# Attention phase: the per-head-group loops of TensorE, ScalarE and VectorE unrolled at build time

A Trainium2 kernel in raw Bass, reviewed for correctness before it was run.

## The reference

~~~python
import numpy as np
import jax
import jax.numpy as jnp
def _softmax(x, axis=-1):
    return jax.nn.softmax(x, axis=axis)
def _gelu(x):
    return jax.nn.gelu(x, approximate=True)
def _silu(x):
    return jax.nn.silu(x)
def _sigmoid(x):
    return jax.nn.sigmoid(x)
def _layernorm(x, axis=-1, eps=1e-05):
    m = jnp.mean(x, axis=axis, keepdims=True)
    v = jnp.var(x, axis=axis, keepdims=True)
    return (x - m) / jnp.sqrt(v + eps)
def _scatter_add(tgt, idx, src, axis=0):
    return tgt.at[idx].add(src)
def _segment_sum(src, seg, n):
    return jax.ops.segment_sum(src, seg, n)
kernel_name = 'mk_flamingo_gated_d1_seqx_r8_923132'
def setup_inputs(seed: int=0):
    np.random.seed(seed)
    _w = jnp.asarray
    def _rec_inputs():
        import jax
        import jax.numpy as jnp
        _rk = jax.random.key(seed)
        x = -0.0002928 + 1 * jax.random.normal(jax.random.fold_in(_rk, 1), (32, 64, 512), jnp.float32)
        _lenS = 64 - jax.random.randint(jax.random.fold_in(_rk, 7), (32,), 0, max(1, 64 // 4) + 1, jnp.int32)
        _lenS2 = 64 - jax.random.randint(jax.random.fold_in(_rk, 8), (32,), 0, max(1, 64 // 4) + 1, jnp.int32)
        _ctx_4096P = jax.random.normal(jax.random.fold_in(_rk, 11), (32, 16, 512), jnp.float32)
        _ctx_4096c = jax.random.dirichlet(jax.random.fold_in(_rk, 511), 0.3 * jnp.ones((16,), jnp.float32), (32, 64))
        _ctx_4096t = jnp.einsum('bsk,bkd->bsd', _ctx_4096c, _ctx_4096P)
        _ctx_4096t = _ctx_4096t * jax.lax.rsqrt(jnp.mean(jnp.square(_ctx_4096t)) + 1e-12) * 0.953939
        ctx_4096 = -2.8382e-05 + 0.999851 * (_ctx_4096t + 0.3 * jax.random.normal(jax.random.fold_in(_rk, 611), (32, 64, 512), jnp.float32))
        _validS = jnp.arange(64)[None, :] < _lenS[:, None]
        _validS2 = jnp.arange(64)[None, :] < _lenS2[:, None]
        _causal = jnp.tril(jnp.ones((64, 64), dtype=bool))
        mask_1x1xSxS2_ff0 = jnp.where(jnp.ones((1, 1, 64, 64), dtype=bool), 0.0, -1000000000.0).astype(jnp.float32)
        _g = jax.random.normal(jax.random.fold_in(_rk, 9001), (2, 1), jnp.float32)
        _g = jnp.sign(_g) * jnp.maximum(jnp.abs(_g), 1.0) + (_g == 0) * 1.0
        g_xattn = _g[0]
        g_ffn = _g[1]
        return (x, ctx_4096, mask_1x1xSxS2_ff0, g_xattn, g_ffn)
    x, ctx_4096, mask_1x1xSxS2_ff0, g_xattn, g_ffn = _rec_inputs()
    def _L0_xattn_setup():
        import jax, jax.numpy as jnp
        import numpy as np
        B, Q, K, D = (1, 128, 6404, 512)
        H, KVH, HD = (32, 8, 128)
        GROUPS = H // KVH
        EPS = 1e-05
        def _rmsnorm(x, w):
            xf = x.astype(jnp.float32)
            var = jnp.mean(xf * xf, axis=-1, keepdims=True)
            return (xf * jax.lax.rsqrt(var + EPS)).astype(x.dtype) * w
        key = jax.random.key(seed)
        ks = jax.random.split(key, 8)
        s = 0.02
        return {'hidden_states': jax.random.normal(ks[0], (B, Q, D), jnp.float32), 'cross_attention_states': jax.random.normal(ks[1], (B, K, D), jnp.float32), 'attention_mask': jnp.zeros((B, 1, Q, K), jnp.float32), 'Wq': jax.random.normal(ks[2], (H * HD, D), jnp.float32) * s, 'Wk': jax.random.normal(ks[3], (KVH * HD, D), jnp.float32) * s, 'Wv': jax.random.normal(ks[4], (KVH * HD, D), jnp.float32) * s, 'Wo': jax.random.normal(ks[5], (D, H * HD), jnp.float32) * s, 'q_norm_w': jnp.ones((HD,), jnp.float32), 'k_norm_w': jnp.ones((HD,), jnp.float32)}
    _L0_xattn_all = _L0_xattn_setup()
    _L0_xattn_in = {k: v for k, v in _L0_xattn_all.items() if k in ('Wq', 'Wk', 'Wv', 'Wo', 'q_norm_w', 'k_norm_w')}
    del _L0_xattn_all
    def _L0_ffn_setup():
        import jax, jax.numpy as jnp
        import numpy as np
        HIDDEN = 512
        MOE_INTER = 128
        SHARED_INTER = 512
        NUM_EXPERTS = 16
        TOP_K = 2
        def _moe_forward(x, gate_w, w_gate_up, w_down, shared_w_gate_up, shared_w_down):
            orig_shape = x.shape
            x2 = x.reshape(-1, orig_shape[-1])
            gu_s = x2 @ shared_w_gate_up.T
            g_s, u_s = jnp.split(gu_s, 2, axis=-1)
            shared_out = jax.nn.silu(g_s) * u_s @ shared_w_down.T
            logits = x2 @ gate_w.T
            probs = jax.nn.softmax(logits, axis=-1)
            topk_vals, topk_idx = jax.lax.top_k(probs, TOP_K)
            topk_vals = topk_vals / jnp.sum(topk_vals, axis=-1, keepdims=True)
            combine = jnp.sum(jax.nn.one_hot(topk_idx, NUM_EXPERTS, dtype=x2.dtype) * topk_vals[..., None], axis=1)
            gu = jnp.einsum('th,eih->eti', x2, w_gate_up)
            g, u = jnp.split(gu, 2, axis=-1)
            act = jax.nn.silu(g) * u
            out_e = jnp.einsum('eti,ehi->eth', act, w_down)
            moe_out = jnp.einsum('eth,te->th', out_e, combine)
            return (moe_out + shared_out).reshape(orig_shape)
        key = jax.random.key(seed)
        ks = jax.random.split(key, 6)
        s = 0.02
        hidden_states = jax.random.normal(ks[0], (2, 256, HIDDEN), dtype=jnp.float32)
        gate_w = jax.random.normal(ks[1], (NUM_EXPERTS, HIDDEN), dtype=jnp.float32) * s
        w_gate_up = jax.random.normal(ks[2], (NUM_EXPERTS, 2 * MOE_INTER, HIDDEN), dtype=jnp.float32) * s
        w_down = jax.random.normal(ks[3], (NUM_EXPERTS, HIDDEN, MOE_INTER), dtype=jnp.float32) * s
        shared_w_gate_up = jax.random.normal(ks[4], (2 * SHARED_INTER, HIDDEN), dtype=jnp.float32) * s
        shared_w_down = jax.random.normal(ks[5], (HIDDEN, SHARED_INTER), dtype=jnp.float32) * s
        return {'hidden_states': hidden_states, 'gate_w': gate_w, 'w_gate_up': w_gate_up, 'w_down': w_down, 'shared_w_gate_up': shared_w_gate_up, 'shared_w_down': shared_w_down}
    _L0_ffn_all = _L0_ffn_setup()
    _L0_ffn_in = {k: v for k, v in _L0_ffn_all.items() if k in ('gate_w', 'w_gate_up', 'w_down', 'shared_w_gate_up', 'shared_w_down')}
    del _L0_ffn_all
    return {'x': x, 'ctx_4096': ctx_4096, 'mask_1x1xSxS2_ff0': mask_1x1xSxS2_ff0, 'g_xattn': g_xattn, 'g_ffn': g_ffn, 'L0_xattn_Wq': _L0_xattn_in['Wq'], 'L0_xattn_Wk': _L0_xattn_in['Wk'], 'L0_xattn_Wv': _L0_xattn_in['Wv'], 'L0_xattn_Wo': _L0_xattn_in['Wo'], 'L0_xattn_q_norm_w': _L0_xattn_in['q_norm_w'], 'L0_xattn_k_norm_w': _L0_xattn_in['k_norm_w'], 'L0_ffn_gate_w': _L0_ffn_in['gate_w'], 'L0_ffn_w_gate_up': _L0_ffn_in['w_gate_up'], 'L0_ffn_w_down': _L0_ffn_in['w_down'], 'L0_ffn_shared_w_gate_up': _L0_ffn_in['shared_w_gate_up'], 'L0_ffn_shared_w_down': _L0_ffn_in['shared_w_down']}
def reference(x, ctx_4096, mask_1x1xSxS2_ff0, g_xattn, g_ffn, L0_xattn_Wq, L0_xattn_Wk, L0_xattn_Wv, L0_xattn_Wo, L0_xattn_q_norm_w, L0_xattn_k_norm_w, L0_ffn_gate_w, L0_ffn_w_gate_up, L0_ffn_w_down, L0_ffn_shared_w_gate_up, L0_ffn_shared_w_down):
    import jax
    import jax.numpy as jnp
    def _L0_xattn_ref(hidden_states, cross_attention_states, attention_mask, Wq, Wk, Wv, Wo, q_norm_w, k_norm_w):
        import jax, jax.numpy as jnp
        import numpy as np
        B, Q, K, D = (1, 128, 6404, 512)
        H, KVH, HD = (32, 8, 128)
        GROUPS = H // KVH
        EPS = 1e-05
        def _rmsnorm(x, w):
            xf = x.astype(jnp.float32)
            var = jnp.mean(xf * xf, axis=-1, keepdims=True)
            return (xf * jax.lax.rsqrt(var + EPS)).astype(x.dtype) * w
        bsz, q_len, _ = hidden_states.shape
        kv_len = cross_attention_states.shape[1]
        q = (hidden_states @ Wq.T).reshape(bsz, q_len, H, HD).transpose(0, 2, 1, 3)
        k = (cross_attention_states @ Wk.T).reshape(bsz, kv_len, KVH, HD).transpose(0, 2, 1, 3)
        v = (cross_attention_states @ Wv.T).reshape(bsz, kv_len, KVH, HD).transpose(0, 2, 1, 3)
        q = _rmsnorm(q, q_norm_w)
        k = jnp.repeat(k, GROUPS, axis=1)
        v = jnp.repeat(v, GROUPS, axis=1)
        k = _rmsnorm(k, k_norm_w)
        scale = 1.0 / np.sqrt(HD)
        scores = jnp.einsum('bhqd,bhkd->bhqk', q, k) * scale
        scores = scores + attention_mask[:, :, :, :kv_len]
        probs = jax.nn.softmax(scores.astype(jnp.float32), axis=-1).astype(q.dtype)
        out = jnp.einsum('bhqk,bhkd->bhqd', probs, v)
        out = out.transpose(0, 2, 1, 3).reshape(bsz, q_len, H * HD)
        return out @ Wo.T
    def _L0_ffn_ref(hidden_states, gate_w, w_gate_up, w_down, shared_w_gate_up, shared_w_down):
        import jax, jax.numpy as jnp
        import numpy as np
        HIDDEN = 512
        MOE_INTER = 128
        SHARED_INTER = 512
        NUM_EXPERTS = 16
        TOP_K = 2
        def _moe_forward(x, gate_w, w_gate_up, w_down, shared_w_gate_up, shared_w_down):
            orig_shape = x.shape
            x2 = x.reshape(-1, orig_shape[-1])
            gu_s = x2 @ shared_w_gate_up.T
            g_s, u_s = jnp.split(gu_s, 2, axis=-1)
            shared_out = jax.nn.silu(g_s) * u_s @ shared_w_down.T
            logits = x2 @ gate_w.T
            probs = jax.nn.softmax(logits, axis=-1)
            topk_vals, topk_idx = jax.lax.top_k(probs, TOP_K)
            topk_vals = topk_vals / jnp.sum(topk_vals, axis=-1, keepdims=True)
            combine = jnp.sum(jax.nn.one_hot(topk_idx, NUM_EXPERTS, dtype=x2.dtype) * topk_vals[..., None], axis=1)
            gu = jnp.einsum('th,eih->eti', x2, w_gate_up)
            g, u = jnp.split(gu, 2, axis=-1)
            act = jax.nn.silu(g) * u
            out_e = jnp.einsum('eti,ehi->eth', act, w_down)
            moe_out = jnp.einsum('eth,te->th', out_e, combine)
            return (moe_out + shared_out).reshape(orig_shape)
        return _moe_forward(hidden_states, gate_w, w_gate_up, w_down, shared_w_gate_up, shared_w_down)
    x = x + jnp.tanh(g_xattn[0]) * _L0_xattn_ref(_layernorm(x, axis=-1), ctx_4096, mask_1x1xSxS2_ff0, L0_xattn_Wq, L0_xattn_Wk, L0_xattn_Wv, L0_xattn_Wo, L0_xattn_q_norm_w, L0_xattn_k_norm_w)
    x = x + jnp.tanh(g_ffn[0]) * _L0_ffn_ref(_layernorm(x, axis=-1), L0_ffn_gate_w, L0_ffn_w_gate_up, L0_ffn_w_down, L0_ffn_shared_w_gate_up, L0_ffn_shared_w_down)
    return x
_drawn_inputs = setup_inputs
def setup_inputs(seed=0):
    import zlib
    import numpy as np
    out = dict(_drawn_inputs(seed))
    spreads = {'L0_xattn_q_norm_w': (1.0, 0.6), 'L0_xattn_k_norm_w': (1.0, 0.6)}
    factors = {'L0_ffn_gate_w': 3.747, 'L0_ffn_w_gate_up': 3.513, 'L0_ffn_w_down': 3.511}
    for name, (base, spread) in spreads.items():
        noise = np.random.default_rng([zlib.crc32(name.encode()), seed]).standard_normal(out[name].shape)
        drawn = base * np.exp(spread * noise) if base else spread * noise
        out[name] = jnp.asarray(drawn.astype(out[name].dtype))
    for name, factor in factors.items():
        out[name] = (out[name] * factor).astype(out[name].dtype)
    return out
~~~

## The kernel before

This version passed the check below.

Parts that the change does not touch are left out, as marked.

~~~python
from contextlib import ExitStack
import numpy as np
import concourse.bass as bass
from concourse import mybir
F32 = mybir.dt.float32
F32R = mybir.dt.float32r
BF16 = mybir.dt.bfloat16
I32 = mybir.dt.int32
U32 = mybir.dt.uint32
ALU = mybir.AluOpType
ACT = mybir.ActivationFunctionType
AX = mybir.AxisListType.X
P = 128
B, S, D = 32, 64, 512
T = B * S
KD = D // P
H, KVH, HD = 32, 8, 128
HG = H // KVH
NT = T // P
CT = 2 * P
NC = T // CT
CB = CT // S
STEPS = KVH * NC
BY_DMA = (4, STEPS - NC)
TURNED = (3, STEPS - NC)
E, EI = 16, 128
SI = 512
NB = (2 * T + E * (P - 1)) // P
PAIRS = (NB - 3) // 2
YT = 8
EPS = 1e-5
LN2_GROUPS = ((0, 4), (4, 8), (8, 14), (14, 16))
PLACE = (2, 1, 3, 0)
KV_PIECES = ((0, 512), (512, 1024), (1024, 1536), (1536, 2048), (2048, 3072), (3072, 4096), (4096, 5120), (5120, 6144),
             (6144, 8192))
WARM = 62
def build(nc, x, ctxT, wk, wv, w_att, w_shd, mask, g_x, g_f, q_w, k_w, gate, w_gu, w_dn, out):
    kbuf = nc.dram_tensor("kbuf", [KVH, NC // 2, 4, P, P], F32, kind="Internal").ap()
    pbuf = nc.dram_tensor("pbuf", [P, 4, P], F32, kind="Internal").ap()
    vbuf = nc.dram_tensor("vbuf", [STEPS, P, CT], F32, kind="Internal").ap()
    h2buf = nc.dram_tensor("h2buf", [T, D], F32, kind="Internal").ap()
    ybuf = nc.dram_tensor("ybuf", [2 * T + 2 * P, D], F32, kind="Internal").ap()
# ... lines 43 to 48 left out
    with ExitStack() as ctx:
        def sb(name, shape, dt=F32, stack=ctx):
            return stack.enter_context(nc.sbuf_tensor(name, shape, dt))
        def sem(name):
            return ctx.enter_context(nc.semaphore(name))
# ... lines 54 to 71 left out
        accf = acc[:].rearrange("p n d -> p (n d)")
        with ExitStack() as a:
            hT = sb("hT", [P, NC, 2, KD, CT], F32R, a)
        with ExitStack() as a:
            act_hl = sb("act_hl", [P, 4, 4, 2, 512], F32R, a)
        with ExitStack() as a:
            sb("below_h2_first", [P, 4096], F32, a)
            h2_first = sb("h2_first", [P, 4, D], F32, a)
        wgu = sb("wgu", [P, E, KD * 2 * EI])
        with ExitStack() as a:
            W = [[sb(f"w{p}{'hl'[q]}", [P, 4096], F32R, a) for q in range(2)] for p in range(2)]
        with ExitStack() as a:
            xgT = [sb(f"xgT{q}", [P, KD, P], F32, a) for q in range(2)]
            sge = sb("sge", [P, EI], F32, a)
# ... lines 86 to 88 left out
            dn_hi = sb("dn_hi", [P, 2048], F32R, a)
            with ExitStack() as b:
                dn_raw = sb("dn_raw", [P, 2048], F32, b)
            dn_lo = sb("dn_lo", [P, 2048], F32R, a)
            act_first = sb("act_first", [P, 2, 512], F32R, a)
        with ExitStack() as a:
            sb("shared_gate_up", [P, 2 * 4096], F32, a)
            act_raw = sb("act_raw", [P, 4, 2048], F32, a)
        with ExitStack() as a:
            sb("below_lgT", [P, 2 * 4096], F32, a)
            lgT = sb("lgT", [3 * E, T], F32, a)
        wpad = sb("wpad", [P, 4 * 4096])
        with ExitStack() as a:
            craw = sb("craw", [P, KD, CT], F32, a)
            c_hi = [sb(f"c_hi{q}", [P, KD, CT], F32R, a) for q in range(2)]
# ... lines 104 to 116 left out
            rs1 = sb("rs1", [P, 1], F32, a)
        with ExitStack() as a:
            qs = sb("qs", [P, 2, 2 * CB, S], F32, a)
            sq = sb("sq", [P, 2, 2 * CB, S], F32, a)
# ... lines 121 to 138 left out
            rc = sb("rc", [P, 8], F32, a)
        with ExitStack() as a:
            h2 = [sb(f"h2{q}", [P, D], F32, a) for q in range(4)]
            ohr = sb("ohr", [P, 2, NT, P], BF16, a)
        with ExitStack() as a:
            sb("below_ohb", [P, 3 * T], F32, a)
            ohb = sb("ohb", [P, 2, NT, 2, NB], BF16, a)
# ... lines 146 to 148 left out
            ebt = sb("ebt", [1, NB, E], BF16, a)
        with ExitStack() as a:
            y = [sb(f"y{q}", [P, 2, D], F32, a) for q in range(YT)]
        wdn = sb("wdn", [P, E, D])
# ... lines 153 to 172 left out
        graw = sb("graw", [P, KD * E])
        with ExitStack() as a:
            g_hl = sb("g_hl", [P, KD, P], F32R, a)
            sqT = sb("sqT", [P, 16, 32], F32, a)
        with ExitStack() as a:
            sb("below_sst", [P, KD * P], F32, a)
            sst = sb("sst", [P, 8, 32], F32, a)
        with ExitStack() as a:
            xg01 = [sb(f"xg{q}", [P, D], F32, a) for q in range(2)]
        ra = sb("ra", [P, NT, E])
        rb = sb("rb", [P, NT, E])
        oh1 = sb("oh1", [P, NT, E])
        oh2 = sb("oh2", [P, NT, E])
        with ExitStack() as a:
            pbT = sb("pbT", [P, 4, 4, 32], F32, a)
            pt_raw = sb("pt_raw", [P, 4, 4, 32], F32, a)
# ... lines 189 to 196 left out
        PS = [ctx.enter_context(nc.psum_tensor(f"ps{q}", [P, 512], F32)) for q in range(8)]
# ... lines 198 to 249 left out
        def pT_before(i, d):
            if not isinstance(i, int):
                return d + 2
            if BY_DMA[0] <= i < BY_DMA[1]:
                return i // 2 + 2
            return i if i < BY_DMA[0] else i - (BY_DMA[1] - BY_DMA[0]) // 2
        def turned(j):
            return not isinstance(j, int) or TURNED[0] <= j < TURNED[1]
        def h2_tile(n):
            return h2_first[:, n, :] if n < 4 else h2[n % 4][:]
        def group_of(n):
            return 1 + sum(n >= n1 for n0, n1 in LN2_GROUPS)
        def h2_ready(n):
            if n < 4:
                return h2_act, n + 1
            return (h2_done, 1 + (n - 5) // 2) if n % 2 else (h2_act, 5 + (n - 4) // 2)
        @block.sync
        def _(sp):
# ... lines 268 to 352 left out
            for d in range(BY_DMA[0] // 2):
                for odd in range(2):
                    next_loads(d, odd)
            with sp.Fori(0, (BY_DMA[1] - BY_DMA[0]) // 2) as k:
                next_loads(k + BY_DMA[0] // 2, 0, k=k)
                next_loads(k + BY_DMA[0] // 2, 1)
# ... lines 359 to 426 left out
        def _(pool):
# ... lines 428 to 442 left out
            pool.wait_ge(pool_const, 6)
            with pool.Fori(0, NT) as n:
                pool.wait_ge(ln_var, n + 1)
                pool.tensor_tensor(rs1[:], ve1[:], mhalf[:, 0:1], ALU.pow).then_inc(ln_rt, 1)
# ... lines 447 to 474 left out
            split_v(2)
            with pool.Fori(3, STEPS - 2) as j:
                inverse_root(j)
                split_v(j)
# ... lines 479 to 535 left out
        def act_part(c, it, x_):
            return act_first[:, x_, :] if c == it == 0 else act_hl[:, c, it, x_, :]
        def split_product(pe, dst, l_hi, l_lo, r_hi, r_lo, first, last):
            pe.matmul(dst, l_hi, r_lo, start=first, stop=False)
            pe.matmul(dst, l_lo, r_hi, start=False, stop=False)
            return pe.matmul(dst, l_hi, r_hi, start=False, stop=last)
        @block.tensor
        def _(pe):
# ... lines 544 to 549 left out
            pe.sem_inc(pv_done, 2)
            def kv_half(j, cp, tt, bank=None, first=False):
                for k in range(KD):
                    if j == 0 and bank is not None:
                        pe.wait_ge(kvw_lo, k + 1)
                    if j == 1 and bank is not None and k % 2 == 0:
                        pe.wait_ge(kvw_lo, 5 + k // 2)
                    if j == 2 and first and k % 2 == 0:
                        pe.wait_ge(kvw_lo, 7 + k // 2)
                    w = slice((j % 2) * 2048 + k * 512, (j % 2) * 2048 + (k + 1) * 512)
                    ts = slice(tt * P, (tt + 1) * P)
                    mm = split_product(pe, PS[j if bank is None else bank][:], c_hi[cp][:, k, ts], c_lo[cp][:, k, ts],
                                       W[j // 2][0][:, w], W[j // 2][1][:, w], k == 0, k == KD - 1)
                return mm
# ... lines 564 to 567 left out
            def values_and_turns(n, cp, tt):
                for j in range(2):
                    if j == 1 and isinstance(n, int) and n < 2:
                        pe.wait_ge(kvw_lo, len(KV_PIECES))
                    pe.wait_ge(v_evac, 2 * n + 1 + j)
                    kv_half(2 + j, cp, tt, first=isinstance(n, int) and n == 0).then_inc(v_done, 1)
                pe.wait_ge(h_done, n + 1)
                for k in range(KD):
# ... lines 576 to 590 left out
            chunk(1, 2, 1)
            with pe.Fori(1, NC // 2) as m:
                for cp in range(2):
                    chunk(2 * m + cp, 4 * m + 2 * cp, cp)
# ... lines 595 to 629 left out
            def transpose_probs(i, odd, bank=2):
                for m in range(4):
                    if m % 2 == 0:
                        pe.wait_ge(p_ready, 2 * i + 1 + m // 2)
                    src = pb[:, 2 * m:2 * m + 2, :]
                    dst = PS[bank + m % 2][:, m // 2 * P:(m // 2 + 1) * P] if odd else PS[6][:, m * P:(m + 1) * P]
                    mm = pe.transpose(dst, src.rearrange("p b s -> p (b s)"), ident[:])
                mm.then_inc(pT_done, 1)
# ... lines 638 to 693 left out
                    transpose_probs(i, odd)
                q_head(1, 1 - odd, pair_q, w_q, (2, 3)).then_inc(q_done, 1)
                probs_v(i - 1, 1 - odd)
                if last:
                    pe.wait_ge(h2T_lo, 2)
                scores(d + odd, 1 - odd)
                if not turn:
                    q_sums(i + 1)
                if last:
                    transpose_h2(2, 0)
                    transpose_h2(3, 1)
                dma = turn and by_dma(i, odd)
                if not odd and not dma:
                    pe.wait_ge(acc_done, 2 * i)
                    transpose_probs(i, odd)
                outputs(i - 1, w_before, w_o, o_ready, turn, dma)
            for k in range(KD):
                pe.wait_ge(w_lo, k + 1)
                mm = q_head(0, 0, 0, W[0], (k,))
            mm.then_inc(q_done, 1)
            q_head(1, 0, 0, W[0]).then_inc(q_done, 1)
            scores(0, 0)
            pe.wait_ge(acc_zero, 2)
            q_sums(0)
            def opening():
                for i in range(2):
                    for h in range(2):
                        pe.wait_ge(q_sq, 2 * i + 1 + h)
                        q_head(h, 1 - i, i, W[0]).then_inc(q_done, 1)
                    pe.wait_ge(s_scaled, i + 1)
                    pe.wait_ge(ss_turned, i + 1)
                    scores(i, 1 - i)
                    q_sums(i + 1)
                    if i == 0:
                        transpose_probs(0, 0)
                    else:
                        pe.wait_ge(pT_evac, 2)
                        transpose_probs(1, 1, 6)
                pe.wait_ge(q_sq, 5)
                q_head(0, 1, 1, W[0]).then_inc(q_done, 1)
                probs_v(0, 0)
                pe.wait_ge(q_sq, 6)
                q_head(1, 1, 1, W[0]).then_inc(q_done, 1)
                pe.wait_ge(w_lo, 8)
                pe.wait_ge(pT_evac, 4)
                pe.wait_ge(a_hi, 6)
                pe.wait_ge(a_lo, 6)
                pe.wait_ge(acc_done, 2)
                project_out(0, W[0], (0, 1, 2, 3))
                probs_v(1, 1)
                pe.wait_ge(s_scaled, 3)
                pe.wait_ge(ss_turned, 3)
                scores(1, 1)
                pe.wait_ge(const_dve, 6)
                pe.wait_ge(acc_done, 4)
                transpose_probs(2, 0)
                outputs(1, W[0], W[0])
                step(1, 1, 2, W[0], W[0], W[0])
            def group(d0, p, first=False, last=False):
                i0 = 2 * d0
                if first:
                    opening()
                else:
                    step(d0, 0, 0, W[p], W[1 - p], W[1 - p], turn=not last)
                    step(d0, 1, 1, W[p], W[1 - p], W[p], o_ready=i0 + 8, turn=not last)
                with pe.Fori(1 if first else 0, NC // 2 - 2) as t:
                    step(d0 + 1 + t, 0, t + 1, W[p], W[p], W[p], turn=not last)
                    step(d0 + 1 + t, 1, t + 2, W[p], W[p], W[p], turn=not last)
                step(d0 + NC // 2 - 1, 0, NC // 2 - 1, W[p], W[p], W[p], last=last, turn=not last)
                if not last:
                    step(d0 + NC // 2 - 1, 1, 0, W[1 - p], W[p], W[p], q_ready=i0 + 12)
            group(0, 0, first=True)
            for gg in range(KVH // 2 - 1):
                for p in range(2):
                    group(NC // 2 + NC * gg + NC // 2 * p, 1 - p)
            group((STEPS - NC) // 2, 1, last=True)
            r = STEPS - 2
            pe.wait_ge(a_hi, 4 * r + 4)
            pe.wait_ge(a_lo, 4 * r + 4)
            pe.wait_ge(acc_done, 2 * r + 1)
            project_out(1, W[1], (0, 1, 2, 3))
            pe.wait_ge(h2T_hi, 4)
            pe.wait_ge(h2T_lo, 4)
            pe.wait_ge(w_lo, STEPS + 7)
            gate_up_half(0, 0, 0)
            transpose_probs(STEPS - 1, 1)
            gate_up_half(0, 0, 1, (0, 1))
            probs_v(r, 0)
            gate_up_half(0, 0, 1, (2,))
            pe.wait_ge(w_lo, STEPS + 8)
            gate_up_half(0, 0, 1, (3,))
            pe.wait_ge(a_hi, 4 * r + 6)
            pe.wait_ge(a_lo, 4 * r + 6)
            pe.wait_ge(acc_done, 2 * r + 2)
            project_out(0, W[1], (0, 1, 2, 3))
            probs_v(r + 1, 1)
            pe.wait_ge(acc_done, 2 * r + 3)
            project_out(1, W[1], (0, 1, 2, 3))
            pe.wait_ge(a_hi, 4 * r + 10)
            pe.wait_ge(a_lo, 4 * r + 10)
            pe.wait_ge(acc_done, 2 * r + 4)
            project_out(0, W[1], (0, 1, 2, 3))
            pe.wait_ge(a_hi, 4 * STEPS + 4)
            pe.wait_ge(a_lo, 4 * STEPS + 4)
            pe.wait_ge(acc_done, 2 * STEPS + 1)
            project_out(1, W[1], (0, 1, 2, 3))
            def gate_up(c, it, halves=(0, 1)):
                if halves[0] == 0:
                    pe.wait_ge(act_f, 4 * c + it + 1)
                for u in halves:
                    gate_up_half(c, it, u)
            def logits(c):
                pe.wait_ge(h2T_hi, 4 * c + 4)
                pe.wait_ge(h2T_lo, 4 * c + 4)
                pe.wait_ge(lg_evac, c)
                for k in range(KD):
                    for x_ in (1, 0):
                        mm = pe.matmul(PS[7][:], g_hl[:, k, :], hT[:, 2 * c:2 * c + 2, x_, k, :],
                                       start=(k == 0 and x_ == 1), stop=(k == KD - 1 and x_ == 0))
                mm.then_inc(lg_done, 1)
            def next_h2(n):
                if n >= 7:
                    pe.wait_ge(h2T_lo, n - 2)
                transpose_h2(n, 4 + (n - 4) % 3)
            def down(c, it, tl):
                c0, ts = it * 512, slice(tl * P, (tl + 1) * P)
                parts = [act_part(c, it, x_)[:, ts] for x_ in range(2)]
                return split_product(pe, PS[4 * (c % 2) + tl][:], parts[0], parts[1],
                                     dn_hi[:, c0:c0 + 512], dn_lo[:, c0:c0 + 512], it == 0, it == 3)
            def down_by_slice(c):
                for it in range(1 if c == 0 else 0, 4):
                    pe.wait_ge(act_lo, 4 * c + it + 1)
                    for tl in range(4):
# ... lines 827 to 932 left out
            for b in range(4, 6):
                expert_step(b, 0, b)
            with pe.Fori(1, NB // 6) as six:
                for j in range(6):
                    expert_step(6 * six + j, six, j)
# ... lines 938 to 955 left out
        def _(act):
# ... lines 957 to 1003 left out
            for tt in range(2):
                kv_tile(1, 2 + tt, 1, tt)
            with act.Fori(1, NC // 2 - 1) as m:
                for cp in range(2):
                    for tt in range(2):
                        kv_tile(2 * m + cp, 4 * m + 2 * cp + tt, cp, tt)
            for n in range(NT - 4, NT):
                kv_tile(n // 2, n, n // 2 % 2, n % 2, n_last=(n == NT - 1))
            split_first(range(4, 8))
            act.wait_ge(hT_lo, NT)
            def q_out(h, j):
                act.wait_ge(q_done, 2 * j + 1 + h)
                act.activation(qs[:, h].rearrange("p b s -> p (b s)"), PS[h][:], ACT.Copy,
                               scale=wqk[:, 0:1]).then_inc(q_copy, 1)
            def squares(h, j):
                if not isinstance(j, int) or turned(j - 1):
                    act.wait_ge(sq_turned, 2 * (j - 1 - TURNED[0]) + h + 1)
                else:
                    act.wait_ge(ss_done, j + 1)
                act.activation(sq[:, h].rearrange("p b s -> p (b s)"), PS[h][:], ACT.Square).then_inc(q_sq, 1)
            def exps(j):
                for hp in range(2):
                    act.wait_ge(s_sub, 2 * j + 1 + hp)
                    act.activation(pb[:, CB * hp:CB * hp + CB, :], pb[:, CB * hp:CB * hp + CB, :], ACT.Exp).then_inc(
                        s_exp, 1)
            for h in range(2):
                q_out(h, 0)
                squares(h, 0)
            def probs_hi(i, odd, bank=2, d=None):
                if by_dma(i, odd):
                    act.wait_ge(p_back, 64 * d)
                    act.wait_ge(pv_done, 2 * i + 2)
                    act.copy(pt_even(0).rearrange("p m (q i) -> p q m i", q=4), pt_raw[:]).then_inc(pT_hi, 2)
                    return
                act.wait_ge(pT_done, pT_before(i, d) + 1)
                if odd:
                    for q in range(2):
                        act.copy(pt_odd(0, q), pT_odd(q, bank)).then_inc(pT_hi, 1)
                else:
                    act.wait_ge(pv_done, 2 * i + 2)
                    act.copy(pt_even(0), pT_even()).then_inc(pT_hi, 2)
            def a_hi_tile(i, bp):
                if bp == 1:
                    act.wait_ge(o_done, 2 * i + 1)
                    act.wait_ge(a_lo, 4 * i + 6)
                for b2 in range(2):
                    act.wait_ge(pv_done, 2 * i + 3 + b2)
                    act.copy(ah[:, bp, :, b2, :], pv_view(bp, b2)).then_inc(a_hi, 1)
            def split_slice(i, w, sl):
                act.wait_ge(wr_in, 16 * i + 16)
                act.copy(w[0][:, bass.ds(sl * 512, 512)] if not isinstance(sl, int) else
                         w[0][:, sl * 512:(sl + 1) * 512], wraw[:]).then_inc(w_hi, 1)
            def act_step(d, odd, w, sl):
                i = 2 * d + odd
                act.wait_ge(s_done, i + 1)
                q_out(0, i + 1)
                squares(0, i + 1)
                if odd:
                    probs_hi(i, 1, d=d)
                q_out(1, i + 1)
                squares(1, i + 1)
                a_hi_tile(i - 1, 0)
                if not odd and not by_dma(i, odd):
                    probs_hi(i, 0)
                a_hi_tile(i - 1, 1)
                if by_dma(i, odd) and False:
                    probs_hi(i, 0, d=d)
                split_slice(i, w, sl)
                if by_dma(i, odd):
                    probs_hi(i, 0, d=d)
                exps(i + 1)
            def act_group(d0, p, t0=0):
                with act.Fori(t0, NC // 2) as t:
                    for odd in range(2):
                        act_step(d0 + t, odd, W[1 - p], 2 * t + odd)
            act.wait_ge(s_done, 1)
            q_out(0, 1)
            squares(0, 1)
            q_out(1, 1)
            exps(0)
            squares(1, 1)
            probs_hi(0, 0)
            split_slice(0, W[1], 0)
            act.wait_ge(s_done, 2)
            q_out(0, 2)
            squares(0, 2)
            exps(1)
            q_out(1, 2)
            squares(1, 2)
            probs_hi(1, 1, 6)
            split_slice(1, W[1], 1)
            act.wait_ge(s_done, 3)
            q_out(0, 3)
            squares(0, 3)
            a_hi_tile(0, 0)
            exps(2)
            a_hi_tile(0, 1)
            q_out(1, 3)
            squares(1, 3)
            a_hi_tile(1, 0)
            probs_hi(2, 0)
            a_hi_tile(1, 1)
            split_slice(2, W[1], 2)
            exps(3)
            act_step(1, 1, W[1], 3)
            act_group(0, 0, 2)
            for gg in range(KVH // 2 - 1):
                for p in range(2):
                    act_group(NC // 2 + NC * gg + NC // 2 * p, 1 - p)
            act.wait_ge(g_in, 16)
            act.wait_ge(const_dve, 8)
            act.copy(g_hl[:, :, 0:E], graw[:].rearrange("p (k e) -> p k e", k=KD)).then_inc(g_hi_ok, 1)
            def normalise(n):
                act.wait_ge(nb_ok, group_of(n))
                act.wait_ge(rt3, group_of(n))
                if n >= 8:
                    act.wait_ge(h2_stored[n % 4], 16 * (n // 4) + 16)
                act.activation(h2_tile(n), acc[:, n, :], ACT.Identity, bias=nb3[:, n:n + 1],
                               scale=rs3[:, n:n + 1]).then_inc(h2_act, 1)
            def h2T_out(n, bank):
                act.wait_ge(h2T_done, n + 1)
                act.copy(hT[:, n // 2, 0, :, (n % 2) * P:(n % 2 + 1) * P],
                         PS[bank][:].rearrange("p (k t) -> p k t", k=KD)).then_inc(h2T_hi, 1)
            def silu_shared(c, it):
                act.wait_ge(gu_done, 8 * c + 2 * it + 1)
                act.wait_ge(act_f, 4 * c + it + 2)
                dst = sgt[0][:] if c else pb[:].rearrange("p b s -> p (b s)")
                act.activation(dst, PS[2 * (it % 2)][:], ACT.Silu).then_inc(sil, 1)
            def logits_out(c):
                act.wait_ge(lg_done, c + 1)
                act.copy(lgT[:, c * 512:(c + 1) * 512], PS[7][0:3 * E, :]).then_inc(lg_evac, 1)
            for t in range(NC - 3):
                act_step((STEPS - NC + t) // 2, t % 2, W[0], t)
            i = STEPS - 3
            act.wait_ge(s_done, i + 1)
            q_out(0, i + 1)
            squares(0, i + 1)
            probs_hi(i, 1)
# ... lines 1142 to 1207 left out
            def act_block(b, q):
# ... lines 1209 to 1212 left out
                silu(b + 1, 1 - q)
            with act.Fori(0, PAIRS) as m:
                for q in range(2):
                    act_block(2 * m + q, q)
# ... lines 1217 to 1222 left out
            for c in range(4):
                for it in range(1 if c == 0 else 0, 4):
                    act_round(c, it)
            for n in range(NT):
# ... lines 1227 to 1230 left out
        def _(dve):
# ... lines 1232 to 1323 left out
            for tt in range(2):
                kv_tile(1, 2 + tt, 1, tt)
            with dve.Fori(1, NC // 2 - 1) as m:
                for cp in range(2):
                    for tt in range(2):
# ... lines 1329 to 1336 left out
            def add_out(count, bp, tile):
                dve.wait_ge(o_done, count)
                dst = accf[:, bass.ds(tile * D, D)] if not isinstance(tile, int) else \
                    accf[:, tile * D:(tile + 1) * D]
                dve.tensor_tensor(dst, PS[6 + bp][:], dst, ALU.add).then_inc(acc_done, 1)
# ... lines 1342 to 1364 left out
            def softmax(j, *meanwhile, turn_before=None):
                per_row = lambda t: t[:].unsqueeze(2).to_broadcast([P, 8, S])
                dve.wait_ge(ss_done, j + 2)
                if not turned(j):
                    dve.transpose(sst[:].rearrange("p b r -> p (b r)"), PS[2][:, 0:256]).then_inc(ss_turned, 1)
                    dve.wait_ge(ss_turned, j + 1)
                    dve.tensor_scalar(qv[:], sst[:, :, 0], HD * EPS, None, ALU.add).then_inc(q_var, 1)
                else:
                    if j is TURNED[0]:
                        dve.wait_ge(const_dve, 6)
# ... lines 1375 to 1409 left out
            def probs_lo(i, odd, bank=2):
                if odd:
                    for q in range(2):
                        dve.wait_ge(pT_hi, 2 * i + 1 + q)
                        dve.tensor_tensor(pt_odd(1, q), pT_odd(q, bank), pt_odd(0, q), ALU.subtract).then_inc(pT_evac, 1)
                else:
                    dve.wait_ge(pT_hi, 2 * i + 2)
                    if by_dma(i, odd):
# ... lines 1418 to 1422 left out
            def slice_lo(i, w, sl):
                dve.wait_ge(w_hi, i + 9)
                ws = bass.ds(sl * 512, 512) if not isinstance(sl, int) else slice(sl * 512, (sl + 1) * 512)
                dve.tensor_tensor(w[1][:, ws], wraw[:], w[0][:, ws], ALU.subtract).then_inc(w_lo, 1)
            def residual(n, b):
                row = acc[:, n, :] if isinstance(n, int) else acc[:, bass.ds(n, 1), :].rearrange("p a d -> p (a d)")
                st = st3[:, n, :] if isinstance(n, int) else st3[:, bass.ds(n, 1), :].rearrange("p a d -> p (a d)")
                dve.wait_ge(x3_in[b], 8 * (n - b) + 16)
                dve.scalar_tensor_tensor(out=row, in0=row, scalar=tg[:, 0:1], in1=xt3[b][:],
                                         op0=ALU.mult, op1=ALU.add).then_inc(x1_done, 1)
                dve.wait_ge(x1_done, n + 1)
                dve.bn_stats(st, row).then_inc(st_done, 1)
            def dve_step(d, odd, w, sl, tile_before, tile, complete=(None, None), turn=True):
                i = 2 * d + odd
                if by_dma(i, odd):
                    dve.wait_ge(p_ready, 2 * i + 2)
                    dve.wait_ge(p_out, 16 * (d - 1))
                    dve.transpose(pbT[:].rearrange("p c m i -> p (c m i)"),
                                  pb[:].rearrange("p (m z) (h j) -> p (z h) m j", z=2, h=2)).then_inc(p_turned, 1)
                if turn:
                    turn_squares(i + 1, 0)
                if odd:
                    probs_lo(i, 1)
                if turn:
                    sum_squares(i + 1, 0)
                    if odd:
                        slice_lo(i - 1, w, sl - 1)
                    turn_squares(i + 1, 1)
                    sum_squares(i + 1, 1)
                    split_sums(i + 1)
                if complete[0] is not None:
                    residual(complete[0], 1)
                a_rest(i - 1, 0)
                if complete[1] is not None:
                    residual(complete[1], 0)
                if turn and not odd and not by_dma(i, odd):
                    probs_lo(i, 0)
                def while_root():
                    if not turn and not odd:
                        probs_lo(i, 0)
                    add_out(2 * i - 1, 1, tile_before)
                    a_rest(i - 1, 1)
                def while_exp():
                    add_out(2 * i, 0, tile)
                softmax(i + 1, while_root, while_exp, turn_before=d - 1 if by_dma(i, odd) else None)
                if by_dma(i, odd):
                    probs_lo(i, 0)
                if odd or not turn:
                    slice_lo(i, w, sl)
            rest_first(range(4, 8))
            softmax(0)
            dve.wait_ge(v_stored, 16 * NT + 16)
            dve.wait_ge(k_stored, 16 * NT + 16)
            def opening():
                softmax(1, lambda: probs_lo(0, 0), lambda: None)
                slice_lo(0, W[1], 0)
                softmax(2, lambda: probs_lo(1, 1, 6), lambda: a_rest(0, 0))
                a_rest(0, 1)
                slice_lo(1, W[1], 1)
                dve.tensor_copy(quarters[:].rearrange("p (x q) b -> p x q b", x=2),
                                quarter[:].unsqueeze(1).unsqueeze(3).to_broadcast([P, 2, 4, 8])).then_inc(const_dve, 1)
                dve.wait_ge(acc_zero, 3)
                add_out(2, 0, 0)
                dve_step(1, 0, W[1], 2, 1, 2)
                dve_step(1, 1, W[1], 3, 3, 4)
            def group(d0, p, first=False):
                if first:
                    opening()
                else:
                    dve_step(d0, 0, W[1 - p], 0, NT - 3, NT - 2)
                    dve_step(d0, 1, W[1 - p], 1, NT - 1, 0)
                with dve.Fori(1 if first else 0, NC // 2 - 1) as t:
                    dve_step(d0 + 1 + t, 0, W[1 - p], 2 * t + 2, 4 * t + 1, 4 * t + 2)
                    dve_step(d0 + 1 + t, 1, W[1 - p], 2 * t + 3, 4 * t + 3, 4 * t + 4)
            group(0, 0, first=True)
            dve.wait_ge(pool_const, 6)
            dve.tensor_copy(trib[:], tri[:]).then_inc(const_dve, 1)
            dve.memset(g_hl[:].rearrange("p k e -> p (k e)").bitcast(F32), 0.0).then_inc(const_dve, 1)
            for gg in range(KVH // 2 - 1):
                for p in range(2):
                    group(NC // 2 + NC * gg + NC // 2 * p, 1 - p)
            dve.wait_ge(g_hi_ok, 1)
            dve.wait_ge(const_dve, 8)
            dve.tensor_tensor(g_hl[:, :, 2 * E:3 * E], graw[:].rearrange("p (k e) -> p k e", k=KD), g_hl[:, :, 0:E],
                              ALU.subtract).then_inc(g_lo_ok, 1)
            d0 = (STEPS - NC) // 2
            dve_step(d0, 0, W[0], 0, NT - 3, NT - 2, turn=False)
            dve_step(d0, 1, W[0], 1, NT - 1, 0, turn=False)
            dve.wait_ge(const_act, 1)
            dve_step(d0 + 1, 0, W[0], 2, 1, 2, (None, 0), turn=False)
            for t in range(3, NC - 3):
                dve_step(d0 + t // 2, t % 2, W[0], t, 2 * t - 3, 2 * t - 2, (2 * t - 5, 2 * t - 4), turn=False)
            def statistics(z):
                n0, n1 = LN2_GROUPS[z]
                for n in range(n0, n1):
                    dve.wait_ge(st_done, n + 1)
                    dve.bn_aggr(mv3[:, n, :], st3[:, n, :]).then_inc(mv_done, 1)
                dve.wait_ge(mv_done, n1)
                dve.tensor_scalar(ve3[:, n0:n1], mv3[:, n0:n1, 1], EPS, None, ALU.add).then_inc(var3, 1)
            def normalise(n):
                dve.wait_ge(rt3, group_of(n))
                if n >= 8:
                    dve.wait_ge(h2_stored[n % 4], 16 * (n // 4) + 16)
                dve.tensor_scalar(h2_tile(n), acc[:, n, :], mv3[:, n, 0:1], rs3[:, n:n + 1], ALU.subtract,
                                  ALU.mult).then_inc(h2_done, 1)
            def shift(z):
                ts = slice(*LN2_GROUPS[z])
                dve.wait_ge(rt3, z + 1)
                dve.scalar_tensor_tensor(out=nb3[:, ts], in0=mv3[:, ts, 0], scalar=-1.0, in1=rs3[:, ts],
                                         op0=ALU.mult, op1=ALU.mult).then_inc(nb_ok, 1)
            def h2T_rest(n, bank):
                dve.wait_ge(h2T_hi, n + 1)
                part = [hT[:, n // 2, x_, :, (n % 2) * P:(n % 2 + 1) * P] for x_ in range(2)]
                dve.tensor_tensor(part[1], PS[bank][:].rearrange("p (k t) -> p k t", k=KD), part[0],
                                  ALU.subtract).then_inc(h2T_lo, 1)
            def shared_in(c, it):
                dve.wait_ge(sil, 4 * c + it + 1)
                dve.wait_ge(gu_done, 8 * c + 2 * it + 2)
                cs = slice(it * 512, (it + 1) * 512)
                gate = sgt[0][:] if c else pb[:].rearrange("p b s -> p (b s)")
                dve.tensor_tensor(act_raw[:, PLACE[c], cs], PS[2 * (it % 2) + 1][:], gate, ALU.mult).then_inc(act_f, 1)
            i = STEPS - 3
            probs_lo(i, 1)
            statistics(0)
            residual(5, 1)
            a_rest(i - 1, 0)
            residual(6, 0)
            def while_root():
                add_out(2 * i - 1, 1, 7)
                a_rest(i - 1, 1)
            def while_exp():
                shift(0)
                add_out(2 * i, 0, 8)
            softmax(i + 1, while_root, while_exp)
            slice_lo(i, W[0], NC - 3)
            i = STEPS - 2
            h2T_rest(0, 2)
# ... lines 1560 to 1716 left out
            gated(0, 0)
            def dve_block(b, q, first=False):
                dve.wait_ge(eT_done, b + 1)
                dve.tensor_copy(acteT[:], PS[4][:, 0:P]).then_inc(eT_evac, 1)
                if not isinstance(b, int) or b + 1 < NB:
                    gated(b + 1, 1 - q)
                dve.wait_ge(ed_done, b + 1)
                if not first:
                    dve.wait_ge(y_st[q], 8 * (b - q))
                dve.tensor_copy(ye[q][:], PS[5 + q][:]).then_inc(ye_ok, 1)
            for b in range(2):
                dve_block(b, b, first=True)
            with dve.Fori(1, PAIRS) as m:
                for q in range(2):
                    dve_block(2 * m + q, q)
# ... lines 1732 to 1761 left out
def kernel(**inputs):
# ... lines 1763 to 1793 left out
    aps = {k: nc.dram_tensor(f"in_{k}", v.shape, mybir.dt.from_np(v.dtype), kind="ExternalInput").ap()
           for k, v in arrays.items()}
    out = nc.dram_tensor("out_0", (NT, P, D), F32, kind="ExternalOutput").ap()
# ... lines 1797 to 1800 left out
~~~

## The change

The steady-state steps of the attention phase ran in runtime `Fori` loops on the tensor, scalar and vector engines. This version writes those steps out with Python `range` loops over the same trip numbers. Step numbers, weight slices and accumulator tiles become build-time constants, and the loop branches and register arithmetic disappear. The order of work, the buffers and the semaphore targets are meant to stay as they were.

~~~diff
--- before.py
+++ after.py
@@ -755,9 +755,9 @@
                     opening()
                 else:
                     step(d0, 0, 0, W[p], W[1 - p], W[1 - p], turn=not last)
                     step(d0, 1, 1, W[p], W[1 - p], W[p], o_ready=i0 + 8, turn=not last)
-                with pe.Fori(1 if first else 0, NC // 2 - 2) as t:
+                for t in range(1 if first else 0, NC // 2 - 2):
                     step(d0 + 1 + t, 0, t + 1, W[p], W[p], W[p], turn=not last)
                     step(d0 + 1 + t, 1, t + 2, W[p], W[p], W[p], turn=not last)
                 step(d0 + NC // 2 - 1, 0, NC // 2 - 1, W[p], W[p], W[p], last=last, turn=not last)
                 if not last:
@@ -1072,9 +1072,9 @@
                 if by_dma(i, odd):
                     probs_hi(i, 0, d=d)
                 exps(i + 1)
             def act_group(d0, p, t0=0):
-                with act.Fori(t0, NC // 2) as t:
+                for t in range(t0, NC // 2):
                     for odd in range(2):
                         act_step(d0 + t, odd, W[1 - p], 2 * t + odd)
             act.wait_ge(s_done, 1)
             q_out(0, 1)
@@ -1490,9 +1490,9 @@
                     opening()
                 else:
                     dve_step(d0, 0, W[1 - p], 0, NT - 3, NT - 2)
                     dve_step(d0, 1, W[1 - p], 1, NT - 1, 0)
-                with dve.Fori(1 if first else 0, NC // 2 - 1) as t:
+                for t in range(1 if first else 0, NC // 2 - 1):
                     dve_step(d0 + 1 + t, 0, W[1 - p], 2 * t + 2, 4 * t + 1, 4 * t + 2)
                     dve_step(d0 + 1 + t, 1, W[1 - p], 2 * t + 3, 4 * t + 3, 4 * t + 4)
             group(0, 0, first=True)
             dve.wait_ge(pool_const, 6)
~~~

## The check

The check is the build for the chip, then a run in the instruction-level simulator with its race detector on. The run must end, and the outputs must be finite and agree with the reference within bounds. The ways it can end:

A. it passes
B. a data race: two accesses to the same memory (SBUF, PSUM or DRAM) that nothing orders, a PSUM bank conflict among them
C. a semaphore race: a wait that different increments can meet, or an increment or clear that is not ordered with a wait and can change what the wait sees
D. deadlock or hang: instructions wait on each other for ever, whether the build finds the cycle, the simulator stops, or the run times out
E. NaN or inf turns up in an output or on the way
F. wrong values: finite, but they differ from the reference by more than the check allows
G. a read of memory that was never written or still holds another tile's data, or an access out of bounds
H. the build refuses the kernel: no space, an operand or instruction that the hardware rules do not allow, or a check of the builder such as low-precision accumulation
I. the chip stops the program with an error

## The review, before the run

**What changes meaning.** The trip ranges are the same, but `t`, `d`, `i` and `sl` are now Python ints. Each helper that tests `isinstance(…, int)` may therefore take another branch. Constants: `NC` = 8, `STEPS` = 64, `BY_DMA` = (4, 56), `TURNED` = (3, 56).

**Ranges.**
- PE: the first group runs t=1 (i=4,5). Middle groups run d0+1 and d0+2. The last group runs i=58..61.
- ACT: the first call runs i=4..7. The other six have d0=4,8,…,24 and cover i=8..55.
- DVE: the first group runs i=4..7. The others run d0+1..d0+3, so with d0=24 the last trip is d=27, odd=1, i=55.

**Checked and found safe.**
- `pT_before`: for ints in [4, 56), `i // 2 + 2` equals the symbolic `d + 2`.
- `by_dma`: its body is not shown, but by `BY_DMA` every looped ACT and DVE step lies in 4..55. On PE, i=58..61 is covered by `dma = turn and by_dma(i, odd)` with `turn=False`.
- ACT `squares(h, j)`: j is at most 56, so it asks `turned(55)`, which is true. The wait stays `2 * (j - 1 - TURNED[0]) + h + 1`.
- `split_slice`, `slice_lo` and `add_out` have int forms. `sl` stays in 0..7 and `tile` is at most 12.
- The `p_out` wait `16 * (d - 1)` has the same values.

**The doubtful place: `turned(j)` inside DVE `softmax`.** `dve_step` calls `softmax(i + 1, …)`, so the last looped trip (i=55) calls `softmax(56)`.
- Before, j was symbolic, and `not isinstance(j, int)` made `turned(j)` true.
- Now the test is `3 <= 56 < 56`, which is false. DVE takes the other branch: `dve.transpose(sst…, PS[2][:, 0:256])`, then `qv` from `sst[:, :, 0]`.

That branch needs the sums of squares that PE's `q_sums(56)` would have put in `PS[2]`. PE does not make them. Its step for i=55, `step(d0 + NC // 2 - 1, 1, 0, …, q_ready=i0 + 12)`, lies outside the loop and leaves `turn` at its default. `q_sums(i + 1)` runs only under `if not turn`.

DVE itself ran `turn_squares(56, …)`, `sum_squares` and `split_sums` in this same `dve_step`, because `turn=True`. So step 56 is produced by the turned path and consumed by the plain one. The last turned index is really 56, one past what `TURNED` says for ints. The low end agrees: `dve_step(1, 0)` gives j=3.

**What is read.** By the Trainium skill's "VectorE: DVE Perf Modes" page, the DVE transpose works on 32×32 blocks. `sst[:, :, 0]` is therefore rows 0, 32, 64 and 96 of `PS[2][:, 0:256]`. `transpose_probs(55, 1)` wrote those columns, so they hold old probabilities or sums in the turned layout. Both should be non-negative, and adding `HD * EPS` keeps the inverse root finite (at most about 28). The true sum of squares is near 26, so the right root is about 0.2. Scores of two of one KV head's four query heads, over 512 tokens, get wrong row scales. That changes the softmax and the residual, then the top-2 routing.

**Does something else stop it first?**
- Hang: `wait_ge(ss_done, 58)` is still met by PE's turned sum. `ss_turned` must already rise once per turned step, since j=57 waited for 58 and passed. The plain branch also adds one to `ss_turned` and one to `q_var`.
- Race: `sst` overlays the first half of `sqT`. The transpose waits on `ss_done`, which should follow the sums that read `sqT`. `PS[2]` was last evacuated by `probs_lo(55, 1)` on DVE, after its `pT_hi` waits. PE's next write there, `q_sums(57)`, should come behind the softmax of 56.
- Unwritten memory: `PS[2]` has been written throughout this phase.

The place that deserves least trust is `softmax(56)` on DVE. The hidden turned branch leaves a little room for a race or a count mismatch.

A 4%, B 7%, C 2%, D 6%, E 5%, F 73%, G 2%, H 1%, I 0%

Forecast: F

## The result

The version produced NaN or inf.

~~~text
NonfiniteError: qr has 1280 nan elements, 1.953125%
~~~

## The repair

A later version passed the same check. Against the failing version:

~~~diff
--- before.py
+++ after.py
@@ -16,19 +16,19 @@
 KD = D // P
 H, KVH, HD = 32, 8, 128
 HG = H // KVH
 NT = T // P
 CT = 2 * P
 NC = T // CT
 CB = CT // S
 STEPS = KVH * NC
 BY_DMA = (4, STEPS - NC)
-TURNED = (3, STEPS - NC)
+TURNED = (3, STEPS - NC + 1)
 E, EI = 16, 128
 SI = 512
 NB = (2 * T + E * (P - 1)) // P
 PAIRS = (NB - 3) // 2
 YT = 8
 EPS = 1e-5
 LN2_GROUPS = ((0, 4), (4, 8), (8, 14), (14, 16))
 PLACE = (2, 1, 3, 0)
 KV_PIECES = ((0, 512), (512, 1024), (1024, 1536), (1536, 2048), (2048, 3072), (3072, 4096), (4096, 5120), (5120, 6144),
~~~

## Why

**The fault.** `turned` treats two kinds of step number differently: `return not isinstance(j, int) or TURNED[0] <= j < TURNED[1]`. A symbolic step number always counts as turned. A Python int is tested against `TURNED = (3, STEPS - NC)`, which is 3 to 55.

DVE's `dve_step` calls `softmax(i + 1, ...)`. In the last group that unrolls its loop, `d0` is 24 and `t` runs 0 to 2. The last trip has `d = 27`, `odd = 1`, `i = 55`, so it calls `softmax(56)`. Under `dve.Fori` that 56 was symbolic and took the turned branch. As an int it fails `56 < 56` and takes the plain branch.

The same `dve_step` still ran with `turn=True`, so it called `turn_squares(56, ...)`, `sum_squares` and `split_sums(56)`. On PE, the step for i=55 leaves `turn` at its default (in a left-out line, taken here as true), and the shown `q_sums(i + 1)` stands under `if not turn`. Step 56 was therefore prepared in one form and read in the other. The plain branch turns `PS[2][:, 0:256]` into `sst` and builds `qv` from `sst[:, :, 0]`, although no plain sums for step 56 were put there.

**The message.** 1280 elements at 1.953125% means 65536 elements in all. That is 128 × 8 × 64, the shape of `to_broadcast([P, 8, S])` in `per_row`. Read that way, `qr` holds 1024 distinct roots, each repeated 64 times, and 1280 / 64 = 20 of them are NaN.

The plain branch only adds `HD * EPS` = 0.00128 and clamps nothing. If `inverse_root` uses `ALU.pow` with a negative half, as the shown `rs1` line appears to, any word below −0.00128 becomes NaN. Twenty such words among the 1024 read would give exactly the reported count. The body of `inverse_root` and the line that reads `qr` are left out, so this is an inference.

**The repair.** `TURNED` becomes `(3, STEPS - NC + 1)`, so its last turned step is 56. `softmax(56)` takes the turned branch again, the branch the runtime loop had always given it. `softmax(57)`, called from the first `turn=False` step, stays plain and matches `q_sums(57)` on PE. This removes the cause: the consumer again uses the form the producer made. It does not merely hide the NaN.

The constant also moves one ScalarE wait for each half. `squares(h, 57)` tests `turned(56)`. It used to wait for `ss_done` at 58 and now waits for `sq_turned` at 2 × 53 + h + 1, which is 107 or 108. That suits 54 turned steps (3 to 56) at two halves each. It was not needed to cure `softmax(56)`, and the repaired version passed with it.

The PE and ACT unrolling has no part in the fault as far as the lines show. ACT's unrolled trips ask at most `turned(55)`, which is true in both forms.

**Not settled.** What filled `PS[2][:, 0:256]` at that moment is not shown, nor why about 2% of the words read would be negative. Transposed probabilities alone would not be. No run of the DVE loop alone is shown.

## On a chip

The wrong branch is built into the DVE instruction stream, so a chip would execute it too and normalise step 56 with roots of PSUM contents that are not its plain sums, giving NaN or wrong scores. This rests on the code; no chip run is shown.

## The review in hindsight

The review named the cause exactly: `softmax(56)` becoming plain because `3 <= 56 < 56` is false, while the same step's squares had been prepared in turned form. It chose F and gave E 5%.

The step that went wrong was "Both should be non-negative, and adding `HD * EPS` keeps the inverse root finite (at most about 28)." It took the sign of whatever lay in `PS[2][:, 0:256]` for granted, although it called the contents only "old probabilities or sums".

The shown line `dve.tensor_scalar(qv[:], sst[:, :, 0], HD * EPS, None, ALU.add)` has no clamp, so a single word below −0.00128 makes the root NaN if, as inferred above, it is taken by `ALU.pow` with a negative half. With 1024 words of unproven origin going into an inverse root, E deserved a large share beside F, all the more because a NaN there is caught long before any output is compared.

## What to carry to other kernels

When a runtime loop is unrolled into Python ints, list every helper that tests `isinstance(..., int)` and evaluate it at the first and last trip, including arguments such as `i + 1` that reach one past the loop. A bound that the symbolic form never tested can be off by one and still pass until the value becomes an int. When a wrong branch feeds stale data into a root, allow for NaN, and check the sign of that data before ruling it out.
